# A change to a kernel

A Trainium2 kernel in Tile. Each change is traced through the code before it is run; then its result is given, and at the end why.

## The inputs

From the reference program:

~~~python
kernel_name = 'mk_gnn_resnorm_d2_gnn_r8_920a73'
~~~

The reference program's inputs, by name, type and shape:

~~~text
x: float32 [6250, 160]
src: int32 [200000]
dst: int32 [200000]
edge_attr_10: float32 [200000, 10]
edge_attr_4: float32 [200000, 4]
node_vec1: float32 [6250, 1]
L0_gnn_W1: float32 [64, 64]
L0_gnn_W2: float32 [32, 64]
L0_gnn_W3: float32 [64, 32]
L0_gnn_W4: float32 [32, 32]
L0_gnn_W5: float32 [32, 32]
L0_gnn_Ws: float32 [64, 64]
L0_gnn_Wv: float32 [32, 32]
L1_gnn_W_si0: float32 [64, 64]
L1_gnn_W_si1: float32 [32, 32]
L1_gnn_W_l1_0: float32 [64, 64]
L1_gnn_W_l1_1: float32 [32, 32]
L1_gnn_W_l2_00: float32 [64, 64]
L1_gnn_W_l2_10: float32 [32, 64]
L1_gnn_W_l2_01: float32 [64, 32]
L1_gnn_W_l2_11: float32 [32, 32]
L1_gnn_W_fc1: float32 [10, 100]
L1_gnn_W_fc2: float32 [100, 192]
~~~

## The kernel

This version passes the check below. Parts that the changes do not touch are left out, as marked.

~~~python
import math
from contextlib import ExitStack
import concourse.bass as bass
import concourse.tile as tile
from concourse import bass_isa, mybir
from concourse.bass import ds
from concourse.masks import make_identity
from concourse._compat import with_exitstack
F32 = mybir.dt.float32
BF16 = mybir.dt.bfloat16
I32 = mybir.dt.int32
AF = mybir.ActivationFunctionType
ALU = mybir.AluOpType
AX = mybir.AxisListType
PSUM = bass.MemoryType.PSUM
P = 128
N = 6250
E = 200000
D = 160
M0, M1 = 64, 32
J = 4
CH = P * J
NCH = -(-E // CH)
NB = -(-N // P)
EPS = 1e-5
UNROLL = 4
# ... lines 27 to 30 left out
LIN_S = 1.0 / math.sqrt(M0)
LIN_V = 1.0 / math.sqrt(M1)
FC_SCALE = math.sqrt(2.0) / math.sqrt(10.0) / math.sqrt(100.0)
L2_SCALE = 0.5 / math.sqrt(M0 + M1) / math.sqrt(16.0)
W = 32
NW = N + W + 2
HALF = 312
NWIN = HALF + 2 * (NCH - HALF)
WIDTHS = ((3, 32), (128, 16), (208, 24), (HALF, 32), (NCH, 24))
GRING = 8
PREPARE = 8
LEADS = 67
ROWS = 17
SIZES = (31, 31, 31, 31, 31, 31, 23, 23, 23, 19, 19, 19, 31, 31, 17)
COPIES = 8
LEAD = 3
def expected(node, sign):
    f = math.sqrt(min(1.0, node / N))
    return (E * f + sign * 5.0 * math.sqrt(E * f * (1.0 - f))) / CH
def opening(b):
    return max(0, math.floor(expected(P * b, -1.0)))
def closing(b):
    return min(NCH - 1, math.ceil(expected(P * (b + 1), 1.0)) - 1)
def interleaved():
    units, groups = HALF // 8, list(range(HALF, NCH, 4))
    order = []
    for u in range(units):
        order += range(8 * u, 8 * u + 8)
        while len(groups) > 3 and (17 - (len(groups) - 3) + 1) * units <= (u + 1) * 18:
            order += range(groups[0], min(groups.pop(0) + 4, NCH))
    for g in groups:
        order += range(g, min(g + 4, NCH))
    return order
ORDER = interleaved()
POS = {c: i for i, c in enumerate(ORDER)}
LATE = next(b for b in range(NB) if opening(b) >= HALF)
def closings():
    last = -3
    at = {}
    for i, b in sorted((max(POS[c] for c in range(opening(b), closing(b) + 1)), b) for b in range(NB)):
        last = at[b] = max(i, last + 3)
    return at
CLOSE = closings()
def floor_of(c):
    done = [b for b in range(NB) if CLOSE[b] < POS[c]]
    near = [b for b in done if (b >= LATE) == (c >= HALF)] or [b for b in done if b < LATE]
    return P * (max(near) + 1) if near else 0
def group(c):
    first = 0
    for n in SIZES:
        if c < first + n:
            return first, n
        first += n
def windows(c):
    return (c,) if c < HALF else (HALF + 2 * (c - HALF), HALF + 2 * (c - HALF) + 1)
def width(c):
    return next(w for end, w in WIDTHS if c < end)
@with_exitstack
def gnn_kernel(ctx: ExitStack, tc: tile.TileContext, x, src, dst, ea, sh, avec,
# ... lines 90 to 93 left out
    keep = ctx.enter_context(tc.tile_pool(name="keep", bufs=1))
    rel = keep.tile([P, NCH, J], F32, name="rel")
    srcs = keep.tile([P, NCH, J], I32, name="srcs")
    low = keep.tile([1, NWIN + 1], I32, name="low")
    fits = keep.tile([1, 1], I32, name="fits")
    ident = keep.tile([P, P], F32, name="ident")
    iota = keep.tile([P, W], F32, name="iota")
    early = keep.tile([P, 2, J, D], F32, name="early")
    ahead = {}
    with tc.manual_schedule(), tc.tile_pool(name="ends", bufs=1) as ep:
        dsts = ep.tile([P, NCH, J], I32, name="dsts")
        closed = ep.tile([1, NWIN], F32, name="closed")
        wide = ep.tile([1, NWIN], F32, name="wide")
        def fill(row, chunk, end, value):
            if chunk < end:
                nc.vector.memset(row[:, windows(chunk)[0]:windows(end - 1)[-1] + 1], float(value))
        begin = 0
        for c in range(1, NCH + 1):
            if c == NCH or floor_of(c) != floor_of(begin):
                fill(closed, begin, c, floor_of(begin))
                begin = c
        for (end, w), begin in zip(WIDTHS, (0,) + tuple(e for e, _ in WIDTHS)):
            fill(wide, begin, end, w)
        nc.scalar.dma_start(srcs, src)
        nc.sync.dma_start(dsts, dst)
        nc.gpsimd.iota(iota, pattern=[[1, W]], base=0, channel_multiplier=0,
                       allow_small_or_imprecise_dtypes=True)
        make_identity(nc, ident)
        ahead[0] = gathered(nc, early[:, 0], srcs, x, 0)
        nc.vector.tensor_copy(rel, dsts)
        mm = ep.tile([P, 2, NWIN], F32, name="mm")
# ... lines 125 to 127 left out
        for rows, wins, chunks in parts:
# ... lines 129 to 131 left out
        mx = ep.tile([P, 2, NWIN], F32, name="mx")
        nc.gpsimd.partition_all_reduce(mx.rearrange("p a c -> p (a c)"), mm.rearrange("p a c -> p (a c)"),
                                       P, bass_isa.ReduceOp.max)
        ahead[1] = gathered(nc, early[:, 1], srcs, x, 1)
        nc.vector.memset(low, 0)
        lowf = ep.tile([1, NWIN], F32, name="lowf")
        nc.vector.tensor_scalar(lowf, mx[0:1, 1, :], -1.0, 0.0, op0=ALU.mult, op1=ALU.max)
        nc.vector.tensor_scalar(low[:, 0:NWIN], lowf, float(N), None, op0=ALU.min)
        far = ep.tile([1, 5], F32, name="far")
        span = ep.tile([1, NWIN], F32, name="span")
# ... lines 142 to 146 left out
        nc.vector.tensor_add(closed, closed, mx[0:1, 1, :])
        nc.vector.tensor_reduce(far[:, 4:5], closed, AX.X, ALU.max)
        lim = ep.tile([1, 5], F32, name="lim")
        for i, v in enumerate((0, P * LATE, N + 1, 1, 1)):
            nc.vector.memset(lim[:, i:i + 1], float(v))
        nc.vector.tensor_tensor(far, far, lim, op=ALU.is_lt)
        nc.vector.tensor_reduce(fits, far, AX.X, ALU.min)
        for rows, wins, chunks in parts:
            n = chunks.stop - chunks.start
            nc.vector.tensor_tensor(rel[rows, chunks, :], rel[rows, chunks, :],
                                    mx[rows, 1, wins][:, :, None].to_broadcast([rows.stop - rows.start, n, J]),
                                    op=ALU.add)
    go = nc.values_load(fits[0:1, 0:1], min_val=0, max_val=1,
                        skip_runtime_bounds_check_because="a comparison's result")
    with tc.If(go > 0) as both:
        windowed(tc, x, srcs, rel, low, ident, iota, early, ahead, ea, sh, avec, *weights, out)
    with both.Else():
        general(tc, x, srcs, rel, dst, ea, sh, avec, *weights, out)
def gathered(nc, g, srcs, table, c):
    for j in range(J):
        nc.gpsimd.indirect_dma_start(out=g[:, j, :], out_offset=None, in_=table,
                                     in_offset=bass.IndirectOffsetOnAxis(ap=srcs[:, c, j:j + 1], axis=0))
    return g
@with_exitstack
def windowed(ctx: ExitStack, tc: tile.TileContext, x, srcs, rel, low, ident, iota, early, ahead, ea, sh, avec,
# ... lines 172 to 174 left out
    const = ctx.enter_context(tc.tile_pool(name="const", bufs=1))
    dram = ctx.enter_context(tc.tile_pool(name="dram", bufs=1, space=bass.MemoryType.DRAM))
    ytab = dram.tile([N, D], F32, name="ytab")
    btab = dram.tile([N, D], F32, name="btab")
    etab = dram.tile([ROWS, NCH * CH], F32, name="etab")
    acc = const.tile([P, 5, NW], F32, name="acc")
    bank = ctx.enter_context(tc.tile_pool(name="bank", bufs=1, space=PSUM)).tile([P, 512], F32, name="bank")
    ring = const.tile([P, 3, J, 4, W], F32, name="S")
    eps = const.tile([P, 1], F32, name="eps")
    nc.vector.memset(eps, EPS)
    zero = const.tile([P, 5], F32, name="zero")
    nc.vector.memset(zero, 0.0)
    a_sb = const.tile([P, NB], F32, name="a_sb")
    wb = const.tile([P, 5, D], F32, name="wb")
    wn = const.tile([P, 2 * D], F32, name="wn")
    wn2 = const.tile([M1, 2 * D], F32, name="wn2")
    wc = const.tile([P, 5, D], F32, name="wc")
    fc1 = const.tile([P, 100], F32, name="fc1")
    fc2 = const.tile([100, 192], F32, name="fc2")
    def clear(k):
        nc.scalar.activation(acc[:, k, :], zero[:, 0:1].to_broadcast([P, NW]), AF.Copy)
    def prepare(wp, wpp):
        nc.sync.dma_start(a_sb, avec)
        for w in (wb, wn, wn2, wc):
            nc.vector.memset(w, 0.0)
        for r in range(2):
            nc.sync.dma_start(fc1[64 * r:64 * r + 10, :], wfc1)
        nc.sync.dma_start(fc2, wfc2)
        wss = wp.tile([M0, M0], F32, name="wss")
        nc.sync.dma_start(wss, ws)
        wvs = wp.tile([M1, M1], F32, name="wvs")
        nc.sync.dma_start(wvs, wv)
        def product(name, wt, right, scale):
            k, m = wt.shape
            n = right.shape[1]
            ts = wp.tile([k, m], F32, name=name + "_t")
            nc.sync.dma_start(ts, wt)
            pp = wpp.tile([P, D], F32, name="ph")[:m, :n]
            nc.tensor.matmul(pp, ts, right, start=True, stop=True)
            r = wp.tile([m, n], F32, name=name + "_s")
            nc.scalar.activation(r, pp, AF.Copy, scale=scale)
            return r
        p1 = product("p1", w1t, wss, C0 * LIN_S)
        p2 = product("p2", w2t, wss, C0 * INV3 * LIN_S)
        p3 = product("p3", w3t, wvs, C1 * INV3 * LIN_V)
        p4 = product("p4", w4t, wvs, C1 * INV3 * LIN_V)
        p5 = product("p5", w5t, wvs, C1 * INV6 * LIN_V)
        def put(k, block, half, w, vec, sign=1.0):
            g, r = block, k
            cols = slice(0, M0) if vec is None else slice(M0 + M1 * vec, M0 + M1 * (vec + 1))
            nc.vector.tensor_scalar(wb[32 * r:32 * r + 32, g, cols], w[32 * half:32 * half + 32, :],
                                    sign, None, op0=ALU.mult)
        for half in range(2):
            put(0, half, half, p1, None)
            for i in range(3):
                put(i + 1, half, half, p3, i)
        for i in range(3):
            put(0, 2 + i, 0, p4, i)
            put(i + 1, 2 + i, 0, p2, None)
            put((i + 2) % 3 + 1, 2 + (i + 1) % 3, 0, p5, i)
            put((i + 1) % 3 + 1, 2 + (i + 2) % 3, 0, p5, i, -1.0)
        for o, (w_0, w_1) in enumerate(((wl10, wl11), (wsi0, wsi1))):
            nc.sync.dma_start(wn[0:M0, o * D:o * D + M0], w_0)
            for i in range(2):
# ... lines 239 to 256 left out
    def sums(layer, table, gp, hp):
        with ExitStack() as s:
            wp = s.enter_context(tc.tile_pool(name=f"w{layer}", bufs=2))
            np_ = s.enter_context(tc.tile_pool(name=f"n{layer}", bufs=2))
            if not layer:
                pn = s.enter_context(tc.tile_pool(name="pn", bufs=1, space=PSUM))
                up = s.enter_context(tc.tile_pool(name="up", bufs=1))
            pa = s.enter_context(tc.tile_pool(name=f"pa{layer}", bufs=3 if layer else 4, space=PSUM))
            if layer:
                xp = s.enter_context(tc.tile_pool(name="xp", bufs=1))
                ph_ = s.enter_context(tc.tile_pool(name="ph", bufs=1, space=PSUM))
                pp = s.enter_context(tc.tile_pool(name="pp", bufs=2, space=PSUM))
            s.enter_context(tc.manual_schedule())
            G, S, SH, ET, H, M, PA, AT, RAW = {}, {}, {}, {}, {}, {}, {}, {}, {}
            def load(c):
                if layer or c not in ahead:
                    G[c] = gathered(nc, gp.tile([P, J, D], F32, name="g"), srcs, table, c)
                else:
                    G[c] = ahead.pop(c)
                for first, n in GROUPS:
                    for q in range(4):
                        if POS[c] == fetched[first] + (q if POS[first] >= fetched[first] + 4 else 0):
                            attributes(first, n, q)
            def features(c):
                if c % 4:
                    return
                if POS[c] % 8 >= 4:
                    et = xp.tile([P, 2, CH], F32, name="et")
                else:
                    et = early.rearrange("p a j d -> p (a j d)")
                    et = et[:, :2 * CH].rearrange("p (s e) -> p s e", s=2)
                ET[c // 4] = et
                for i in range(2):
                    if c + 4 <= NCH:
                        nc.sync.dma_start(et[64 * i:64 * i + ROWS, :, :],
                                          etab[:, c * CH:(c + 4) * CH].rearrange("f (s i e) -> f s i e", s=2, i=2)[:, :, i, :])
                    else:
                        for k in range(c + i, NCH, 2):
                            nc.sync.dma_start(et[64 * i:64 * i + ROWS, (k - c) // 2, :], etab[:, k * CH:(k + 1) * CH])
            GROUPS = sorted({group(c) for c in range(NCH)}, key=lambda g: POS[g[0]])
            fetched, last = {}, -2
            for first, n in GROUPS:
                fetched[first] = max(0, POS[first] - 12, last + 2)
                last = POS[first]
            def attributes(first, n, q):
                if not q:
                    RAW[first] = hp.tile([P, 512], F32, name="raw")
                    nc.vector.memset(RAW[first], 0.0)
                nc.sync.dma_start(RAW[first][32 * q:32 * q + n, :],
                                  sh[first:first + n, 32 * q:32 * q + 32, :].rearrange("c p f -> c (p f)"))
            def turn(first):
                sht = SH[first] = hp.tile([P, 16, 32], F32, name="sh1" if first >= HALF else "sh0")
                nc.vector.transpose(sht, RAW.pop(first).rearrange("r (p f) -> r f p", f=16))
            def onehot(c):
                first = group(c)[0]
                if first == c:
                    turn(c)
                w = width(c)
                oh = bank[:, :J * W].rearrange("p (j n) -> p j n", n=W)
                nc.vector.tensor_tensor(oh[:, :, :w], iota[:, None, :w].to_broadcast([P, J, w]),
                                        rel[:, c, :, None].to_broadcast([P, J, w]), op=ALU.is_equal)
                S[c] = ring[:, POS[c] % 3]
                attr = SH[first][:, :, c - first].rearrange("p (j k) -> p j k", j=J)
                nc.vector.tensor_tensor(S[c][:, :, :, :w], oh[:, :, None, :w].to_broadcast([P, J, 4, w]),
                                        attr[:, :, :, None].to_broadcast([P, J, 4, w]), op=ALU.mult)
            def hidden(c):
                if c % 2 == 0:
                    ph = H["p"] = ph_.tile([100, 2, CH], F32, name="ph")
                    for i in range(min(2, NCH - c)):
                        g = 64 * i
                        nc.tensor.matmul(ph[:, i, :], fc1[g:g + 10, :], ET[c // 4][g:g + 10, c % 4 // 2, :],
                                         start=True, stop=True)
                H[c] = wp.tile([100, J, P], F32, name="h")
                nc.scalar.activation(H[c], H["p"][:, c % 2, :].rearrange("f (p j) -> f j p", j=J),
                                     AF.Relu, scale=FC_SCALE)
            def message(c):
                m = M[c] = wp.tile([P, J, 320], F32, name="m")
                h = H.pop(c)
                for q in range(0, J, 2):
                    pw = pp.tile([P, 2, 192], F32, name="pw")
                    for j in range(2):
                        nc.tensor.matmul(pw[:, j, :], h[:, q + j, :], fc2, start=True, stop=True)
                    y = G[c][:, q:q + 2, :]
                    mq = m[:, q:q + 2, :].rearrange("p j (a u) -> p j a u", a=2)
                    nc.vector.tensor_tensor(
                        mq[:, :, :, 0:64], pw[:, :, 0:128].rearrange("p j (a u) -> p j a u", a=2),
                        y[:, :, None, 0:64].to_broadcast([P, 2, 2, 64]), op=ALU.mult)
                    y1 = y[:, :, 64:160].rearrange("p j (d u) -> p j d u", d=3)
                    for a, w in ((0, 128), (1, 160)):
                        nc.vector.tensor_tensor(
                            mq[:, :, a, 64:160].rearrange("p j (d u) -> p j d u", d=3), y1,
                            pw[:, :, None, w:w + 32].to_broadcast([P, 2, 3, 32]), op=ALU.mult)
            def matmuls(c):
                one = S.pop(c)
                t = M.pop(c) if layer else G[c]
                n = t.shape[2]
                h = P // len(windows(c))
                PA[c] = [pa.tile([P, n + D], F32, name="ab") for w in windows(c)]
                for j in range(J):
                    for i, ab in enumerate(PA[c]):
                        nc.tensor.matmul(ab[:, :n], one[h * i:h * i + h, j, :, :], t[h * i:h * i + h, j, :],
                                         start=(j == 0), stop=(j == J - 1), skip_group_check=True)
                del G[c]
            def add(c):
                for w, ab in zip(windows(c), PA.pop(c)):
                    if w % 8 == 0:
                        n = min(8, NWIN - w)
                        _, AT[w // 8] = nc.values_load_multi_w_load_instructions(
                            low[0:1, w:w + n], engines=[mybir.EngineType.DVE], min_val=0, max_val=N,
                            skip_runtime_bounds_check_because="clamped on chip")
                    n = D * (layer + 1)
                    tr = ab[:, n:].rearrange("p (b f) -> p b f", f=W)
                    blocks = ab[:, :n].rearrange("p (l b f) -> p l b f", b=5, f=32)
                    if layer:
                        nc.vector.transpose(tr, blocks[:, 1])
                        nc.vector.transpose(tr[0:32], blocks[0:32, 0])
                    else:
                        nc.vector.transpose(tr, blocks[:, 0])
                    v = acc[:, :, ds(AT[w // 8][w % 8], width(c))]
                    nc.vector.tensor_tensor(v, v, tr[:, :, :width(c)], op=ALU.add)
            T = {}
            def rows(b):
                return min(P, N - b * P)
            def sent_rows(engine, b, to, from_):
                cut = LEADS if CLOSE[b] < NCH - 8 and rows(b) == P else rows(b)
                for part in (slice(0, cut), slice(cut, rows(b))):
                    if part.start < part.stop:
                        engine.dma_start(to[part], from_[part])
            def projected(name, pool, weights, b):
                r = rows(b)
                po = T[name, b] = pool.tile([P, D], F32, name=name)
                for g in range(5):
                    lhs = acc[:, g, b * P:b * P + r]
                    nc.tensor.matmul(po[:r], lhs, weights[:, g, :], start=(g == 0), stop=(g == 4))
            def deviation(b):
                r = rows(b)
                sd = T["sd", b] = np_.tile([P, 1], F32, name="sd")
                nc.scalar.activation(sd[:r], T["mv", b][:r, 1:2], AF.Sqrt, bias=eps[:r])
            def moments(b, z):
                r = rows(b)
                stats = np_.tile([P, 6], F32, name="stats")
                nc.vector.bn_stats(stats[:r], z[:r])
                mv = T["mv", b] = np_.tile([P, 2], F32, name="mv")
                nc.vector.bn_aggr(mv[:r], stats[:r])
            def normed(name, b):
                r = rows(b)
                rs = np_.tile([P, 1], F32, name="rs")
                nc.vector.reciprocal(rs[:r], T.pop(("sd", b))[:r])
                o = T[name, b] = T.pop(("z", b))
                nc.vector.tensor_scalar(o[:r], o[:r], T.pop(("mv", b))[:r, 0:1], rs[:r],
                                        op0=ALU.subtract, op1=ALU.mult)
            def rows_of(name, table, b):
                t = T[name, b] = np_.tile([P, D], F32, name=name)
                sent_rows(nc.sync, b, t, table[b * P:b * P + rows(b), :])
            def fetch(b):
                rows_of("xt", x, b)
            def project(b):
                projected("ph", pn, wb, b)
            def rectify(b):
                r = rows(b)
                rl = T["rl", b] = np_.tile([P, D], F32, name="rl")
                nc.scalar.activation(rl[:r], T.pop(("ph", b))[:r], AF.Relu)
                nc.scalar.activation(acc[:, :, b * P:b * P + r], zero[:, :, None].to_broadcast([P, 5, r]), AF.Copy)
            def residual(b):
                r = rows(b)
                z = T["z", b] = np_.tile([P, D], F32, name="z")
                nc.vector.scalar_tensor_tensor(z[:r], T.pop(("xt", b))[:r], 2.0, T.pop(("rl", b))[:r],
                                               op0=ALU.mult, op1=ALU.add)
                moments(b, z)
            def turned(b):
                r = rows(b)
                x1 = T["x1", b]
                xp = T["xp", b] = pn.tile([P, 2, P], F32, name="xp")
                nc.tensor.transpose(xp[:, 0, :r], x1[:r, 0:P], ident[:r, :r])
                nc.tensor.transpose(xp[:M1, 1, :r], x1[:r, P:D], ident[:r, :r])
            def kept(b):
                r = rows(b)
                xp = T.pop(("xp", b))
                xT = T["xT", b] = np_.tile([P, 2, P], F32, name="xT")
                nc.scalar.activation(xT[:, 0, :r], xp[:, 0, :r], AF.Copy)
                nc.scalar.activation(xT[:M1, 1, :r], xp[:M1, 1, :r], AF.Copy)
            def linear(b):
                r = rows(b)
                xT = T.pop(("xT", b))
                pl = T["pl", b] = pn.tile([P, 2 * D], F32, name="pl")
                nc.tensor.matmul(pl[:r], xT[:, 0, :r], wn, start=True, stop=False)
                nc.tensor.matmul(pl[:r], xT[:M1, 1, :r], wn2, start=False, stop=True)
            def written(b):
                r = rows(b)
                pl = T.pop(("pl", b))
                y = np_.tile([P, D], F32, name="y")
                nc.scalar.activation(y[:r], pl[:r, 0:D], AF.Copy, scale=a_sb[:r, b:b + 1])
                sent_rows(nc.scalar, b, ytab[b * P:b * P + r, :], y)
                base = np_.tile([P, D], F32, name="base")
                nc.vector.scalar_tensor_tensor(base[:r], pl[:r, D:2 * D], a_sb[:r, b:b + 1], T.pop(("x1", b))[:r],
                                               op0=ALU.mult, op1=ALU.add)
                sent_rows(nc.sync, b, btab[b * P:b * P + r, :], base)
            def fetch_base(b):
                rows_of("base", btab, b)
            def project_last(b):
                r = rows(b)
                po = T["po", b] = bank[:, J * W:J * W + D]
                for g in range(5):
                    lhs = acc[:, g, b * P:b * P + r]
                    nc.tensor.matmul(po[:r], lhs, wc[:, g, :], start=(g == 0), stop=(g == 4))
            def residual_last(b):
                r = rows(b)
                z = T["z", b] = np_.tile([P, D], F32, name="z")
                nc.vector.scalar_tensor_tensor(z[:r], T.pop(("po", b))[:r], a_sb[:r, b:b + 1],
                                               T.pop(("base", b))[:r], op0=ALU.mult, op1=ALU.add)
                moments(b, z)
            def sent(b):
                normed("o", b)
                sent_rows(nc.sync, b, out[b * P:b * P + rows(b), :], T.pop(("o", b)))
            if layer:
                stages = [(load, 0), (features, -LEAD), (onehot, 1), (hidden, 1), (add, 4), (message, 2), (matmuls, 3)]
                parts = [(fetch_base, 3), (project_last, 5), (residual_last, 6), (deviation, 7), (sent, 8)]
            else:
                stages = [(load, 0), (onehot, 1), (add, 3), (matmuls, 2)]
                parts = [(fetch, 4), (project, 6), (rectify, 7), (residual, 8), (deviation, 9),
                         (lambda b: normed("x1", b), 10), (turned, 11), (kept, 12), (linear, 13), (written, 14)]
            for t in range(max(CLOSE.values()) + 16):
                if layer and not t:
                    features(ORDER[0])
                for f, lag in stages:
                    if 0 <= t - lag < NCH:
                        f(ORDER[t - lag])
                for f, lag in reversed(parts):
                    for b in range(NB):
                        if CLOSE[b] == t - lag:
                            f(b)
                if not layer:
                    for k in range(2 * t, min(2 * t + 2, 5)):
                        clear(k)
                if not layer and t >= 2 * PREPARE and t % 32 == 0 and t // 32 <= COPIES:
                    part = slice((t // 32 - 1) * (NCH * CH // COPIES), t // 32 * (NCH * CH // COPIES))
                    nc.sync.dma_start(etab[0:10, part], ea[:, part])
                    nc.sync.dma_start(etab[10:ROWS, part], ea[0:ROWS - 10, part])
                if not layer and t == PREPARE:
                    prepare(up, pn)
    with tc.tile_pool(name="g", bufs=GRING) as gp, tc.tile_pool(name="sh", bufs=1) as hp:
        sums(0, x, gp, hp)
        sums(1, ytab, gp, hp)
@with_exitstack
def general(ctx: ExitStack, tc: tile.TileContext, x, srcs, rel, dst, ea, sh, avec,
# ... lines 502 to 504 left out
    const = ctx.enter_context(tc.tile_pool(name="any_const", bufs=1))
    dram = ctx.enter_context(tc.tile_pool(name="any_dram", bufs=1, space=bass.MemoryType.DRAM))
    ytab = dram.tile([N, D], F32, name="ytab")
    dsts = rel.bitcast(I32)
    nc.sync.dma_start(dsts, dst)
    a_sb = const.tile([P, NB], F32, name="a_sb")
    nc.sync.dma_start(a_sb, avec)
    ident = const.tile([P, P], F32, name="ident")
    make_identity(nc, ident)
    iota = const.tile([P, P], F32, name="iota")
    nc.gpsimd.iota(iota, pattern=[[1, P]], base=0, channel_multiplier=0,
                   allow_small_or_imprecise_dtypes=True)
    blk = const.tile([P, NB], F32, name="blk")
    nc.gpsimd.iota(blk, pattern=[[P, NB]], base=0, channel_multiplier=0,
                   allow_small_or_imprecise_dtypes=True)
    zl = const.tile([P, P], BF16, name="zl")
    nc.vector.memset(zl, 0.0)
    zr = const.tile([P, 512], BF16, name="zr")
    nc.vector.memset(zr, 0.0)
    eps = const.tile([P, 1], F32, name="eps")
    nc.vector.memset(eps, EPS)
    bnd = const.tile([1, 2, NB], I32, name="bnd")
    with tc.tile_pool(name="any_rng", bufs=1) as rp, tc.tile_pool(name="any_rngp", bufs=1, space=PSUM) as rpp:
        dstf = rp.tile([P, NCH, J], F32, name="dstf")
        nc.vector.tensor_copy(dstf, dsts)
        mm = rp.tile([P, 2, NCH], F32, name="mm")
        nc.vector.tensor_reduce(mm[:, 0, :], dstf, AX.X, ALU.max)
        nc.vector.tensor_reduce(mm[:, 1, :], dstf, AX.X, ALU.min)
        nc.vector.tensor_scalar(mm[:, 1, :], mm[:, 1, :], -1.0, None, op0=ALU.mult)
        mx = rp.tile([P, 2, NCH], F32, name="mx")
        nc.gpsimd.partition_all_reduce(mx.rearrange("p a c -> p (a c)"), mm.rearrange("p a c -> p (a c)"),
                                       P, bass_isa.ReduceOp.max)
        ends = rp.tile([P, 2], F32, name="ends")
# ... lines 538 to 540 left out
        cs = rp.tile([P, 2, NCH], F32, name="cs")
# ... lines 542 to 544 left out
        t = rp.tile([P, NCH], F32, name="t")
        nc.vector.tensor_scalar(t, mx[:, 1, :], ends[:, 1:2], None, op0=ALU.is_gt)
        touch = rp.tile([P, NCH], F32, name="touch")
        nc.vector.scalar_tensor_tensor(touch, mx[:, 0, :], ends[:, 0:1], t, op0=ALU.is_ge, op1=ALU.mult)
        nc.vector.tensor_mul(cs, cs, touch[:, None, :].to_broadcast([P, 2, NCH]))
        far = rp.tile([P, 2], F32, name="far")
        nc.vector.tensor_reduce(far, cs, AX.X, ALU.max)
        st = rp.tile([P, 2], F32, name="st")
# ... lines 553 to 556 left out
        for i in range(2):
            pt = rpp.tile([1, P], F32, name="pt")
            nc.tensor.transpose(pt, st[:, i:i + 1], ident)
            nc.vector.tensor_copy(bnd[:, i, :], pt[:, :NB])
    wb = const.tile([P, 5, D], F32, name="wb")
    nc.vector.memset(wb, 0.0)
    wn = const.tile([P, 2 * D], F32, name="wn")
    nc.vector.memset(wn, 0.0)
    wn2 = const.tile([M1, 2 * D], F32, name="wn2")
    nc.vector.memset(wn2, 0.0)
    wc = const.tile([P, 4, D], F32, name="wc")
    nc.vector.memset(wc, 0.0)
    fc1 = const.tile([10, 100], F32, name="fc1")
    nc.scalar.dma_start(fc1, wfc1)
    fc2 = const.tile([100, 192], F32, name="fc2")
    nc.scalar.dma_start(fc2, wfc2)
    with tc.tile_pool(name="any_wp", bufs=1) as wp, tc.tile_pool(name="any_wpp", bufs=2, space=PSUM) as wpp:
        wss = wp.tile([M0, M0], F32, name="wss")
        nc.sync.dma_start(wss, ws)
        wvs = wp.tile([M1, M1], F32, name="wvs")
        nc.sync.dma_start(wvs, wv)
        def product(name, wt, right, scale):
            k, m = wt.shape
            n = right.shape[1]
            ts = wp.tile([k, m], F32, name=name + "_t")
            nc.sync.dma_start(ts, wt)
            pp = wpp.tile([m, n], F32, name="pp")
            nc.tensor.matmul(pp, ts, right, start=True, stop=True)
            r = wp.tile([m, n], F32, name=name + "_s")
            nc.scalar.activation(r, pp, AF.Copy, scale=scale)
            return r
# ... lines 588 to 591 left out
        p5 = product("p5", w5t, wvs, C1 * INV6 * LIN_V)
        def put(k, block, half, w, vec, sign=1.0):
            g, r = divmod(5 * k + block, 4)
            cols = slice(0, M0) if vec is None else slice(M0 + M1 * vec, M0 + M1 * (vec + 1))
            nc.vector.tensor_scalar(wb[32 * r:32 * r + 32, g, cols], w[32 * half:32 * half + 32, :],
                                    sign, None, op0=ALU.mult)
        for half in range(2):
# ... lines 599 to 614 left out
        nc.vector.tensor_scalar(wn2, wn2, LIN_V, None, op0=ALU.mult)
        def place(block, half, w, vec):
            g, r = divmod(block, 4)
            cols = slice(0, M0) if vec is None else slice(M0 + M1 * vec, M0 + M1 * (vec + 1))
            nc.scalar.dma_start(wc[32 * r:32 * r + 32, g, cols], w[32 * half:32 * half + 32, :])
        for half in range(2):
# ... lines 621 to 633 left out
    base = const.tile([P, NB, D], F32, name="base")
    def sums(layer, table, acc):
        width = acc.shape[2]
        banks = -(-width // 512)
        with ExitStack() as s:
            pipe_pool = s.enter_context(tc.tile_pool(name=f"any_pipe{layer}", bufs=1))
            work = s.enter_context(tc.tile_pool(name=f"any_work{layer}", bufs=3))
            ps_acc = s.enter_context(tc.tile_pool(name=f"any_psa{layer}", bufs=1, space=PSUM))
            ps_w = s.enter_context(tc.tile_pool(name=f"any_psw{layer}", bufs=2, space=PSUM)) if layer else None
            with tc.For_i(0, NB, 1) as b:
# ... lines 644 to 647 left out
                ids = work.tile([P, P], F32, name="ids", bufs=1)
                first = work.tile([P, 1], F32, name="first", bufs=1)
                nc.vector.tensor_copy(first, blk[:, ds(b, 1)])
                nc.vector.tensor_scalar(ids, iota, first, None, op0=ALU.add)
                ps = ps_acc.tile([P, banks, 512], F32, name="ps")
                for k in range(banks):
                    nc.tensor.matmul(ps[:, k, :], zl, zr, start=True, stop=False, skip_group_check=True)
                def chunk(i):
                    return nc.s_assert_within(lo + i, 0, NCH - 1,
                                              skip_runtime_bounds_check_because="lo + n is at most NCH")
                def load(pipe, i):
                    c = chunk(i)
                    idx = pipe.intermediate_tile([P, J], I32, name="idx")
                    nc.gpsimd.tensor_copy(idx, srcs[:, ds(c, 1), :].rearrange("p a j -> p (a j)"))
                    g = [pipe.intermediate_tile([P, D], F32, name=f"g{j}") for j in range(J)]
                    for j in range(J):
                        nc.gpsimd.indirect_dma_start(
                            out=g[j], out_offset=None, in_=table,
                            in_offset=bass.IndirectOffsetOnAxis(ap=idx[:, j:j + 1], axis=0))
                    s4 = pipe.intermediate_tile([P, J, 4], F32, name="s4")
                    nc.sync.dma_start(s4.rearrange("p j k -> p (j k)"),
                                      sh[ds(c, 1), :, :].rearrange("c p f -> p (c f)"))
                    r = (idx, s4, *g)
                    if layer:
                        et = pipe.intermediate_tile([10, CH], F32, name="et")
                        nc.sync.dma_start(et, ea[:, ds(c * CH, CH)])
                        r = (et,) + r
                    return r
                def compute(pipe, i, r):
# ... lines 677 to 680 left out
                    df = work.tile([P, J], F32, name="df")
                    nc.vector.tensor_copy(df, dsts[:, ds(c, 1), :].rearrange("p a j -> p (a j)"))
                    if layer:
                        ph = ps_w.tile([100, CH], F32, name="ph")
                        nc.tensor.matmul(ph, fc1, et, start=True, stop=True)
                        h = work.tile([100, CH], F32, name="h", bufs=2)
                        nc.scalar.activation(h, ph, AF.Relu, scale=FC_SCALE)
                        hv = h.rearrange("f (p j) -> f j p", j=J)
                    for j in range(J):
                        oh = work.tile([P, P], F32, name="oh")
                        nc.vector.tensor_scalar(oh, ids, df[:, j:j + 1], None, op0=ALU.is_equal)
                        os = work.tile([P, 4, P], F32, name="os")
# ... lines 693 to 696 left out
                        if layer:
                            pw = ps_w.tile([P, 192], F32, name="pw")
# ... lines 699 to 719 left out
    def messages(pw, y, work):
        m = work.tile([P, 384], F32, name="m")
        blocks = m[:, 160:384].rearrange("p (a f) -> p a f", f=32)
        y1 = y[:, M0:].rearrange("p (d u) -> p d u", d=3)
        nc.vector.tensor_mul(m[:, 0:64], pw[:, 0:64], y[:, 0:64])
        nc.vector.tensor_mul(m[:, 64:160].rearrange("p (d u) -> p d u", d=3), y1,
                             pw[:, None, 128:160].to_broadcast([P, 3, 32]))
        nc.vector.tensor_mul(blocks[:, 2:5:2, :], pw[:, 64:128].rearrange("p (a f) -> p a f", a=2),
                             y[:, 0:64].rearrange("p (a f) -> p a f", a=2))
        nc.vector.tensor_mul(blocks[:, 0:7:3, :], y1, pw[:, None, 160:192].to_broadcast([P, 3, 32]))
        return m
    def norm(o, z, rows, pool):
        stats = pool.tile([P, 6], F32, name="stats")
        nc.vector.bn_stats(stats[:rows], z)
        mv = pool.tile([P, 2], F32, name="mv")
        nc.vector.bn_aggr(mv[:rows], stats[:rows])
        sd = pool.tile([P, 1], F32, name="sd")
        nc.scalar.activation(sd[:rows], mv[:rows, 1:2], AF.Sqrt, bias=eps[:rows])
        rs = pool.tile([P, 1], F32, name="rs")
        nc.vector.reciprocal(rs[:rows], sd[:rows])
        nc.vector.tensor_scalar(o, z, mv[:rows, 0:1], rs[:rows], op0=ALU.subtract, op1=ALU.mult)
    with tc.tile_pool(name="any_acc0p", bufs=1) as ap0:
        acc = ap0.tile([P, NB, 4 * D], F32, name="acc0")
        sums(0, x, acc)
        with tc.tile_pool(name="any_n0", bufs=3) as np_, tc.tile_pool(name="any_n0t", bufs=1, space=PSUM) as pt, \
                tc.tile_pool(name="any_n0m", bufs=2, space=PSUM) as pm:
            for b in range(NB):
                r = min(P, N - b * P)
                xt = np_.tile([P, D], F32, name="xt")
                nc.sync.dma_start(xt[:r], x[b * P:b * P + r, :])
                tp = pt.tile([P, 5, P], F32, name="tp")
                for g in range(5):
                    nc.tensor.transpose(tp[:, g, :], acc[:, b, g * P:(g + 1) * P], ident)
                at = np_.tile([P, 5, P], F32, name="at")
                nc.vector.tensor_copy(at[:, 0:2, :], tp[:, 0:2, :])
                nc.scalar.activation(at[:, 2:5, :], tp[:, 2:5, :], AF.Copy)
                ph = pm.tile([P, D], F32, name="ph")
                for g in range(5):
                    nc.tensor.matmul(ph, at[:, g, :], wb[:, g, :], start=(g == 0), stop=(g == 4))
                rl = np_.tile([P, D], F32, name="rl")
                nc.scalar.activation(rl, ph, AF.Relu)
                z = np_.tile([P, D], F32, name="z")
                nc.vector.scalar_tensor_tensor(z[:r], xt[:r], 2.0, rl[:r], op0=ALU.mult, op1=ALU.add)
                x1 = np_.tile([P, D], F32, name="x1")
                norm(x1[:r], z[:r], r, np_)
                xp = pt.tile([P, 2, P], F32, name="xp")
                nc.tensor.transpose(xp[:, 0, :r], x1[:r, 0:P], ident[:r, :r])
                nc.tensor.transpose(xp[:M1, 1, :r], x1[:r, P:D], ident[:r, :r])
                xT = np_.tile([P, 2, P], F32, name="xT")
                nc.scalar.activation(xT[:, 0, :r], xp[:, 0, :r], AF.Copy)
                nc.vector.tensor_copy(xT[:M1, 1, :r], xp[:M1, 1, :r])
                pl = pm.tile([P, 2 * D], F32, name="pl")
                nc.tensor.matmul(pl[:r], xT[:, 0, :r], wn, start=True, stop=False)
                nc.tensor.matmul(pl[:r], xT[:M1, 1, :r], wn2, start=False, stop=True)
                y = np_.tile([P, D], F32, name="y")
# ... lines 775 to 778 left out
    with tc.tile_pool(name="any_acc1p", bufs=1) as ap1:
        acc = ap1.tile([P, NB, 448], F32, name="acc1")
        sums(1, ytab, acc)
        with tc.tile_pool(name="any_n1", bufs=3) as np_, tc.tile_pool(name="any_n1t", bufs=2, space=PSUM) as pt, \
                tc.tile_pool(name="any_n1m", bufs=2, space=PSUM) as pm:
            for b in range(NB):
                r = min(P, N - b * P)
                tp = pt.tile([P, 4, P], F32, name="tp")
                at = np_.tile([P, 4, P], F32, name="at")
# ... lines 788 to 793 left out
                po = pm.tile([P, D], F32, name="po")
# ... lines 795 to 797 left out
                z = np_.tile([P, D], F32, name="z")
                nc.vector.scalar_tensor_tensor(z[:r], po[:r], a_sb[:r, b:b + 1], base[:r, b, :],
                                               op0=ALU.mult, op1=ALU.add)
                o = np_.tile([P, D], F32, name="o")
                norm(o[:r], z[:r], r, np_)
                nc.sync.dma_start(out[b * P:b * P + r, :], o[:r])
def kernel(**inputs):
# ... lines 805 to 809 left out
    def by_component(v):
        return np.concatenate([v[:, :M0], v[:, M0:].reshape(N, M1, 3).transpose(0, 2, 1).reshape(N, 3 * M1)], 1)
    def padded(v, rows, value=0):
        return np.concatenate([v, np.full((rows - v.shape[0],) + v.shape[1:], value, v.dtype)], 0)
    def ends(v, value):
        return padded(v, ep, value).reshape(NCH, P, J).transpose(1, 0, 2)
# ... lines 816 to 832 left out
    args = [nc.dram_tensor(f"in_{k}", v.shape, mybir.dt.from_np(v.dtype), kind="ExternalInput").ap()
            for k, v in arrays.items()]
    args.append(nc.dram_tensor("out_0", (N, D), F32, kind="ExternalOutput").ap())
# ... lines 836 to 841 left out
~~~

## The check

Each version is built for the chip and then run in the instruction-level simulator with its race detector on. The run must end, and the outputs must be finite and agree with the reference within bounds. A version can fail by a data race, a semaphore race, a deadlock, NaN or inf, wrong values, a read of memory that it has not written, or a refusal by the build. The simulator fills memory that was never written with NaN and refuses most reads of bytes that still belong to an earlier tile. Tile gives a tile its slot at its first write; tiles of one tag take their slots in the order in which the code first writes them, while other ready work may be reordered; a deadlock over slots is found when the kernel is built.

## Change 1, to the kernel above

~~~diff
--- before.py
+++ after.py
@@ -36,12 +36,12 @@
 NW = N + W + 2
 HALF = 312
 NWIN = HALF + 2 * (NCH - HALF)
-WIDTHS = ((3, 32), (128, 16), (208, 24), (HALF, 32), (NCH, 24))
+WIDTHS = ((4, 32), (128, 16), (208, 24), (HALF, 32), (NCH, 24))
 GRING = 8
 PREPARE = 8
-LEADS = 67
+LEADS = 94
 ROWS = 17
-SIZES = (31, 31, 31, 31, 31, 31, 23, 23, 23, 19, 19, 19, 31, 31, 17)
+STEP = 30
 COPIES = 8
 LEAD = 3
 def expected(node, sign):
@@ -76,11 +76,9 @@
     near = [b for b in done if (b >= LATE) == (c >= HALF)] or [b for b in done if b < LATE]
     return P * (max(near) + 1) if near else 0
 def group(c):
-    first = 0
-    for n in SIZES:
-        if c < first + n:
-            return first, n
-        first += n
+    begin, end = (0, HALF) if c < HALF else (HALF, NCH)
+    first = c - (c - begin) % STEP
+    return first, 31 if end - first >= STEP else next(n for n in (17, 19, 23, 29, 31) if n >= end - first)
 def windows(c):
     return (c,) if c < HALF else (HALF + 2 * (c - HALF), HALF + 2 * (c - HALF) + 1)
 def width(c):
@@ -179,7 +177,7 @@
     etab = dram.tile([ROWS, NCH * CH], F32, name="etab")
     acc = const.tile([P, 5, NW], F32, name="acc")
     bank = ctx.enter_context(tc.tile_pool(name="bank", bufs=1, space=PSUM)).tile([P, 512], F32, name="bank")
-    ring = const.tile([P, 3, J, 4, W], F32, name="S")
+    ring = const.tile([P, 2, 2, J, 4, W], F32, name="S")
     eps = const.tile([P, 1], F32, name="eps")
     nc.vector.memset(eps, EPS)
     zero = const.tile([P, 5], F32, name="zero")
@@ -261,18 +259,20 @@
             if not layer:
                 pn = s.enter_context(tc.tile_pool(name="pn", bufs=1, space=PSUM))
                 up = s.enter_context(tc.tile_pool(name="up", bufs=1))
-            pa = s.enter_context(tc.tile_pool(name=f"pa{layer}", bufs=3 if layer else 4, space=PSUM))
+            pa = s.enter_context(tc.tile_pool(name=f"pa{layer}", bufs=3 if layer else 2, space=PSUM))
             if layer:
                 xp = s.enter_context(tc.tile_pool(name="xp", bufs=1))
                 ph_ = s.enter_context(tc.tile_pool(name="ph", bufs=1, space=PSUM))
-                pp = s.enter_context(tc.tile_pool(name="pp", bufs=2, space=PSUM))
+                pp = s.enter_context(tc.tile_pool(name="pp", bufs=1, space=PSUM))
             s.enter_context(tc.manual_schedule())
-            G, S, SH, ET, H, M, PA, AT, RAW = {}, {}, {}, {}, {}, {}, {}, {}, {}
+            G, S, SH, ET, H, M, PA, AT, RAW, GP = {}, {}, {}, {}, {}, {}, {}, {}, {}, {}
             def load(c):
+                i, half = divmod(POS[c], 2)
+                if not half:
+                    GP[i] = early if not layer and c in ahead else gp.tile([P, 2, J, D], F32, name="g")
+                G[c] = GP[i][:, half]
                 if layer or c not in ahead:
-                    G[c] = gathered(nc, gp.tile([P, J, D], F32, name="g"), srcs, table, c)
-                else:
-                    G[c] = ahead.pop(c)
+                    gathered(nc, G[c], srcs, table, c)
                 for first, n in GROUPS:
                     for q in range(4):
                         if POS[c] == fetched[first] + (q if POS[first] >= fetched[first] + 4 else 0):
@@ -294,9 +294,9 @@
                         for k in range(c + i, NCH, 2):
                             nc.sync.dma_start(et[64 * i:64 * i + ROWS, (k - c) // 2, :], etab[:, k * CH:(k + 1) * CH])
             GROUPS = sorted({group(c) for c in range(NCH)}, key=lambda g: POS[g[0]])
-            fetched, last = {}, -2
+            fetched, last = {}, -4
             for first, n in GROUPS:
-                fetched[first] = max(0, POS[first] - 12, last + 2)
+                fetched[first] = max(0, POS[first] - 12, last + 4)
                 last = POS[first]
             def attributes(first, n, q):
                 if not q:
@@ -305,20 +305,27 @@
                 nc.sync.dma_start(RAW[first][32 * q:32 * q + n, :],
                                   sh[first:first + n, 32 * q:32 * q + 32, :].rearrange("c p f -> c (p f)"))
             def turn(first):
-                sht = SH[first] = hp.tile([P, 16, 32], F32, name="sh1" if first >= HALF else "sh0")
-                nc.vector.transpose(sht, RAW.pop(first).rearrange("r (p f) -> r f p", f=16))
+                sht = SH[first] = hp.tile([P, 32, 16], F32, name="sh1" if first >= HALF else "sh0")
+                nc.vector.transpose(sht.rearrange("p c f -> p f c"), RAW.pop(first).rearrange("r (p f) -> r f p", f=16))
             def onehot(c):
+                if POS[c] % 2:
+                    return
+                n = min(2, NCH - c)
                 first = group(c)[0]
                 if first == c:
                     turn(c)
                 w = width(c)
-                oh = bank[:, :J * W].rearrange("p (j n) -> p j n", n=W)
-                nc.vector.tensor_tensor(oh[:, :, :w], iota[:, None, :w].to_broadcast([P, J, w]),
-                                        rel[:, c, :, None].to_broadcast([P, J, w]), op=ALU.is_equal)
-                S[c] = ring[:, POS[c] % 3]
-                attr = SH[first][:, :, c - first].rearrange("p (j k) -> p j k", j=J)
-                nc.vector.tensor_tensor(S[c][:, :, :, :w], oh[:, :, None, :w].to_broadcast([P, J, 4, w]),
-                                        attr[:, :, :, None].to_broadcast([P, J, 4, w]), op=ALU.mult)
+                oh = bank[:, :n * J * W].rearrange("p (j n) -> p j n", n=W)
+                nc.vector.tensor_tensor(oh[:, :, :w], iota[:, None, :w].to_broadcast([P, n * J, w]),
+                                        rel[:, c:c + n, :].rearrange("p c j -> p (c j)")[:, :, None].to_broadcast([P, n * J, w]),
+                                        op=ALU.is_equal)
+                pair = ring[:, POS[c] // 2 % 2]
+                for i in range(n):
+                    S[c + i] = pair[:, i]
+                attr = SH[first][:, c - first:c - first + n, :].rearrange("p c (j k) -> p (c j) k", k=4)
+                nc.vector.tensor_tensor(pair.rearrange("p c j k n -> p (c j) k n")[:, :n * J, :, :w],
+                                        oh[:, :, None, :w].to_broadcast([P, n * J, 4, w]),
+                                        attr[:, :, :, None].to_broadcast([P, n * J, 4, w]), op=ALU.mult)
             def hidden(c):
                 if c % 2 == 0:
                     ph = H["p"] = ph_.tile([100, 2, CH], F32, name="ph")
@@ -332,46 +339,66 @@
             def message(c):
                 m = M[c] = wp.tile([P, J, 320], F32, name="m")
                 h = H.pop(c)
-                for q in range(0, J, 2):
-                    pw = pp.tile([P, 2, 192], F32, name="pw")
-                    for j in range(2):
-                        nc.tensor.matmul(pw[:, j, :], h[:, q + j, :], fc2, start=True, stop=True)
-                    y = G[c][:, q:q + 2, :]
-                    mq = m[:, q:q + 2, :].rearrange("p j (a u) -> p j a u", a=2)
+                pw = pp.tile([P, J, 256], F32, name="pw")
+                for j in range(J):
+                    nc.tensor.matmul(pw[:, j, 0:192], h[:, j, :], fc2, start=True, stop=True)
+                y = G[c]
+                mq = m.rearrange("p j (a u) -> p j a u", a=2)
+                nc.vector.tensor_tensor(
+                    mq[:, :, :, 0:64], pw[:, :, 0:128].rearrange("p j (a u) -> p j a u", a=2),
+                    y[:, :, None, 0:64].to_broadcast([P, J, 2, 64]), op=ALU.mult)
+                y1 = y[:, :, 64:160].rearrange("p j (d u) -> p j d u", d=3)
+                for a, w in ((0, 128), (1, 160)):
                     nc.vector.tensor_tensor(
-                        mq[:, :, :, 0:64], pw[:, :, 0:128].rearrange("p j (a u) -> p j a u", a=2),
-                        y[:, :, None, 0:64].to_broadcast([P, 2, 2, 64]), op=ALU.mult)
-                    y1 = y[:, :, 64:160].rearrange("p j (d u) -> p j d u", d=3)
-                    for a, w in ((0, 128), (1, 160)):
-                        nc.vector.tensor_tensor(
-                            mq[:, :, a, 64:160].rearrange("p j (d u) -> p j d u", d=3), y1,
-                            pw[:, :, None, w:w + 32].to_broadcast([P, 2, 3, 32]), op=ALU.mult)
+                        mq[:, :, a, 64:160].rearrange("p j (d u) -> p j d u", d=3), y1,
+                        pw[:, :, None, w:w + 32].to_broadcast([P, J, 3, 32]), op=ALU.mult)
+            def unit(c):
+                if layer or c >= HALF:
+                    return [c]
+                return [c - 1, c] if POS[c] % 2 else []
             def matmuls(c):
-                one = S.pop(c)
-                t = M.pop(c) if layer else G[c]
-                n = t.shape[2]
+                chunks = unit(c)
+                if not chunks:
+                    return
+                n = D * (layer + 1)
                 h = P // len(windows(c))
-                PA[c] = [pa.tile([P, n + D], F32, name="ab") for w in windows(c)]
-                for j in range(J):
-                    for i, ab in enumerate(PA[c]):
-                        nc.tensor.matmul(ab[:, :n], one[h * i:h * i + h, j, :, :], t[h * i:h * i + h, j, :],
-                                         start=(j == 0), stop=(j == J - 1), skip_group_check=True)
-                del G[c]
+                if layer:
+                    PA[c] = [pa.tile([P, n + D], F32, name="ab") for w in windows(c)]
+                else:
+                    both = PA["unit", c] = pa.tile([P, 2, 512], F32, name="ab")
+                    PA[c] = [both[:, i, :n + D] for i in range(2)]
+                    rows = GP[POS[c] // 2][:, :, :, 0:1] if len(chunks) > 1 else G[c][:, None, :, 0:1]
+                    nc.tensor.matmul(both[:, 0, n + D:n + D + J * len(chunks)], S[chunks[0]][:, 0, :, :],
+                                     rows.rearrange("p a j o -> p (a j o)"), start=True, stop=True, skip_group_check=True)
+                for j in range(J * len(chunks)):
+                    k = chunks[j // J]
+                    t = M[k] if layer else G[k]
+                    for i, ab in enumerate(PA[c] if len(chunks) == 1 else [PA[c][j // J]]):
+                        nc.tensor.matmul(ab[:, :n], S[k][h * i:h * i + h, j % J, :, :], t[h * i:h * i + h, j % J, :],
+                                         start=(j % J == 0), stop=(j % J == J - 1), skip_group_check=True)
+                for k in chunks:
+                    del G[k], S[k]
+                    M.pop(k, None)
             def add(c):
-                for w, ab in zip(windows(c), PA.pop(c)):
+                chunks = unit(c)
+                if not chunks:
+                    return
+                wins = [w for k in chunks for w in windows(k)]
+                if not layer:
+                    both = PA.pop(("unit", c))
+                    nc.vector.transpose(both[:, :, D:2 * D], both[:, :, 0:D])
+                for w, ab in zip(wins, PA.pop(c)):
                     if w % 8 == 0:
                         n = min(8, NWIN - w)
                         _, AT[w // 8] = nc.values_load_multi_w_load_instructions(
                             low[0:1, w:w + n], engines=[mybir.EngineType.DVE], min_val=0, max_val=N,
                             skip_runtime_bounds_check_because="clamped on chip")
                     n = D * (layer + 1)
-                    tr = ab[:, n:].rearrange("p (b f) -> p b f", f=W)
-                    blocks = ab[:, :n].rearrange("p (l b f) -> p l b f", b=5, f=32)
+                    tr = ab[:, n:n + D].rearrange("p (b f) -> p b f", f=W)
                     if layer:
+                        blocks = ab[:, :n].rearrange("p (l b f) -> p l b f", b=5, f=32)
                         nc.vector.transpose(tr, blocks[:, 1])
                         nc.vector.transpose(tr[0:32], blocks[0:32, 0])
-                    else:
-                        nc.vector.transpose(tr, blocks[:, 0])
                     v = acc[:, :, ds(AT[w // 8][w % 8], width(c))]
                     nc.vector.tensor_tensor(v, v, tr[:, :, :width(c)], op=ALU.add)
             T = {}
@@ -455,7 +482,7 @@
                 rows_of("base", btab, b)
             def project_last(b):
                 r = rows(b)
-                po = T["po", b] = bank[:, J * W:J * W + D]
+                po = T["po", b] = bank[:, 2 * J * W:2 * J * W + D]
                 for g in range(5):
                     lhs = acc[:, g, b * P:b * P + r]
                     nc.tensor.matmul(po[:r], lhs, wc[:, g, :], start=(g == 0), stop=(g == 4))
@@ -469,7 +496,7 @@
                 normed("o", b)
                 sent_rows(nc.sync, b, out[b * P:b * P + rows(b), :], T.pop(("o", b)))
             if layer:
-                stages = [(load, 0), (features, -LEAD), (onehot, 1), (hidden, 1), (add, 4), (message, 2), (matmuls, 3)]
+                stages = [(load, 0), (features, -LEAD), (onehot, 2), (hidden, 1), (add, 4), (message, 2), (matmuls, 3)]
                 parts = [(fetch_base, 3), (project_last, 5), (residual_last, 6), (deviation, 7), (sent, 8)]
             else:
                 stages = [(load, 0), (onehot, 1), (add, 3), (matmuls, 2)]
@@ -494,7 +521,7 @@
                     nc.sync.dma_start(etab[10:ROWS, part], ea[0:ROWS - 10, part])
                 if not layer and t == PREPARE:
                     prepare(up, pn)
-    with tc.tile_pool(name="g", bufs=GRING) as gp, tc.tile_pool(name="sh", bufs=1) as hp:
+    with tc.tile_pool(name="g", bufs=GRING // 2) as gp, tc.tile_pool(name="sh", bufs=1) as hp:
         sums(0, x, gp, hp)
         sums(1, ytab, gp, hp)
 @with_exitstack
~~~

### Trace

1. The hunks, in order.
 - Constants: first width boundary 3 to 4, `LEADS` 67 to 94, `SIZES` replaced by `STEP = 30`.
 - `group(c)`: computed from `STEP`, so it sets which `sh` rows are loaded.
 - `ring`: `[P,3,J,4,W]` to `[P,2,2,J,4,W]`.
 - Pools: layer 0 `pa` bufs 4 to 2, `pp` bufs 2 to 1.
 - `load`: tag `g` now holds pairs, with `GP` and `early`.
 - `fetched`: spacing 2 to 4.
 - `turn`: `SH` tile becomes `[P,32,16]`, with a strided transpose output.
 - `onehot`: two chunks per call, using `bank` columns 0 to 255.
 - `message`: one `pw` of `[P,J,256]`.
 - `unit`, `matmuls`, `add`: two chunks per `[P,2,512]` tile in layer 0, plus an added matmul.
 - `project_last`: `bank` columns 256 to 415.
 - Layer 1 `onehot` lag 1 to 2; `g` bufs 4.

2. Do pairs stay aligned? NCH is 391, HALF 312, NWIN 470. `interleaved` emits runs of 8 and groups of 4; the short group 388..390 is among the three left to the end. Hence even c has even POS, and c+1 follows it. At c=390, `n = min(2, NCH - c)` is 1. Width boundaries 4, 128, 208 and 312 are even, so one `width(c)` serves a pair. Group firsts 0, 30, ..., 300 and 312, 342, 372 are even, so no pair straddles a group.

3. Do the `sh` reads stay in range? Group 300 has 12 chunks and takes n=17, rows 300..316. Group 342 takes 31, rows 342..372. Group 372 has exactly 19, rows 372..390, the last row. Partitions `32*q + n` stay at or below 127.

4. Can a new `raw` (one buffer) be asked for before the old one is turned? `fetched` is at least last+4, while `turn` runs at POS+1 (layer 0) or POS+2 (layer 1). By hand:
 - POS[0]=0 gives fetched 0.
 - POS[312]=24 gives 12.
 - POS[30]=34 gives 28, with quarters at 28..31.
 - The closest pair is POS[342]=174 and POS[150]=182: fetched 178, quarters 178..181, turn at 183 or 184.
 - POS[270]=330 and POS[372]=340: fetched 334, quarters 334..337.

 Every quarter precedes its turn, and every turn precedes the next memset.

5. Does the transposed layout agree with its reader? Input block f is `[r, p]`; the output is `sht[p, c, f]` seen as `p f c`, so `sht[p, c, f]` holds row c's attribute f of edge row p. The reader takes `[:, c-first:c-first+n, :]` as `(c j) k`: c steps 16 and j steps 4 with J=4, so the merge is exact. The memset zeroes the rows the DMAs do not fill.

6. Does a matmul read unwritten `ring` columns? It reads all 128 columns, while `onehot` writes `:w` of each 32. Chunks 0..3 now have width 32 and sit at POS 0..3, which are exactly both ring slots times both halves. All 32 columns are therefore written once before narrower chunks arrive; later stale columns are finite and land in rows that `tr[:, :, :width(c)]` omits. Closed by `(4, 32)`.

7. Is a ring slot overwritten too soon? In layer 0, pair p is written at t=2p+1, read last at 2p+3, and rewritten at 2p+5. In layer 1 these are 2p+2, 2p+4 and 2p+6. Reads come first in program order, and Tile tracks the overlap.

8. PSUM banks (the Trainium skill gives 8 of 2 KiB per partition). Layer 0: `bank` 1, `pn` tags ph, xp, pl 3, `pa` 2×2 = 4, total 8. Layer 1: `bank` 1, `pa` 3, `ph` 2, `pp` 2, total 8. In `pw`, j=1 covers columns 256..447 of bank 0 and j=2 starts bank 1, so no matmul crosses a bank. `oh` ends at 256, where `po` begins. DVE and PE share `bank`, but it is one tile, and Tile orders same-bank accesses of different engines.

9. SBUF space is tight, so it is added in bytes for layer 1, each tile rounded up to 32:
 - keep 20224
 - acc 125696
 - other const, with ring 8192, 18624
 - g 4×5120 = 20480
 - raw, sh0, sh1 6144
 - h and m 14336
 - n1 2816
 - et 4096

 The sum is 212416. The Trainium skill puts usable space near 208 KiB, about 212,800, so about 400 bytes remain. Left-out lines of `prepare` belong to layer 0, whose `up` pool is closed by then. Layer 0 has no h, m or et: its visible n0 tiles take about 8.9 KB, leaving room for `up`. It fits on the printed tiles.

10. Added matmul: `both[:, 0, 320:328]` from `S[chunks[0]][:, 0, :, :]` and `rows`. The tile is 512 wide, so it is inside bank 0 and beyond the `tr` columns 160..319. `rows` reads column 0 of each gathered row, in both halves for a pair. Its `start=True` clears bank 0's bits, but it is issued before any accumulation, and the next matmul with `j % J == 0` starts anew. Does the rearrange `(a j o)` merge? a steps 640 = 4×160 and o has size one; how the builder treats a trailing unit dim is not shown, though the same file folds a unit dim in `"c p f -> p (c f)"`.

11. For c at or above HALF, the two half-row matmuls write `both[:, 0]` and `both[:, 1]`, which are different banks. That meets the Trainium skill's PSUM rule that different row tiles must not write one bank together. For c below HALF, chunk c-1 accumulates in half 0 and c in half 1, and `wins = [c-1, c]` zips in that order.

12. Does `add` read what exists? `both[:, :, D:2 * D]` takes the transpose of columns 0..159 of both halves, all written. 160 is five blocks of 32, so no block straddles halves. An even c below HALF is now added at POS+4; `project` is at CLOSE+6 and `rectify` at CLOSE+7, so closing order holds. `clear` ends at t=2, before the first add at t=4. `AT` is loaded at w%8==0, the first member of its pair.

13. `early` and `g`: in layer 0, c=0 sets `GP[0] = early` and c=1 takes half 1, both gathered in `gnn_kernel`; c=2 onwards allocates. In layer 1 `if layer` gathers all into `gp` tiles, and `early` serves `features`. Pair i is last read by 2i+4 and its slot is needed at 2i+8. Single-buffered `pw` is consumed inside `message`. Layer 0 `add` precedes `matmuls` within a trip, so two `ab` tiles cause no cycle.

14. `LEADS = 94` splits 128 rows into 94 and 34, both non-empty and disjoint.

15. Forecast: no fault follows from the printed lines. The riskiest new access is the full-width matmul read of the two-slot `ring`, closed by the first four chunks' width of 32. What remains is the SBUF margin of about 400 bytes and the unit-dim rearrange. A pass is expected.

Verdict before the run: it passes the check (chance of passing: 85 in 100).

### Result

The version passed the check. It also gave the right result on a Trainium2 chip.

## Why change 1 passed

A near version deadlocked:

~~~text
DeadlockException: Deadlock detected!
Tile raw_12697 (needed by I-12698, InstMemset from kernel.py::304) is waiting for a slot of tag 'raw' (without tag= or offset=, a tile's tag is its name) of pool 'sh' (bufs=1); all of that tag's slots are held by raw_12171.
Tile g_12947 (needed by I-12950, InstDMACopy from kernel.py::165) is waiting for a slot of tag 'g' (without tag= or offset=, a tile's tag is its name) of pool 'g' (bufs=4); all of that tag's slots are held by g_12613, g_12684, g_12763, g_12868.
[cut]
~~~

From that version to this one:

~~~diff
--- before.py
+++ after.py
@@ -295,7 +295,7 @@
                             nc.sync.dma_start(et[64 * i:64 * i + ROWS, (k - c) // 2, :], etab[:, k * CH:(k + 1) * CH])
             GROUPS = sorted({group(c) for c in range(NCH)}, key=lambda g: POS[g[0]])
-            fetched, last = {}, -2
+            fetched, last = {}, -4
             for first, n in GROUPS:
-                fetched[first] = max(0, POS[first] - 12, last + 2)
+                fetched[first] = max(0, POS[first] - 12, last + 4)
                 last = POS[first]
             def attributes(first, n, q):
~~~

The weak point is the single `raw` slot. This change moves layer 1's `onehot` to lag 2, so `turn`, whose transpose is the last use of `raw`, runs at POS+2, while `load` (lag 0) stands earlier in `stages` and calls `attributes` first in the same trip. `fetched[first] = max(0, POS[first] - 12, last + 4)` keeps the next memset at least two trips behind that turn.

The near version had `last + 2`. POS[312] = 24 and POS[30] = 34, so it fetches group 30 at max(22, 26) = 26, the trip of group 312's layer 1 turn. The memset of the new `raw` then precedes, on the Vector engine, the transpose that frees the old one. The message shows this: `raw_12697`, needed by an `InstMemset`, waits for a slot held by `raw_12171`. The pair is likely groups 30 and 312; the message does not name them. The wait on `g` likely follows: in layer 1 the last reads of a pair are the Vector multiplies of `message`, which stand behind the stuck memset, so no pair is freed.

Layer 0 turns at POS+1, which `last + 2` clears. The original kernel kept lag 1 in both layers, which protected it. The rule, a slot is freed only after its last use, comes from the message and the stated slot rules. `last + 4` puts the three tight fetches at 28, 178 and 334, after the turns at 26, 176 and 332.

The trace in hindsight. The forecast was right. Step 4 decided it: it set `fetched` against turns at POS+1 and POS+2 and computed 28, 178 and 334, all correct; it left unsaid that `load` precedes `onehot` in a trip. One false number: step 9's "visible n0 tiles take about 8.9 KB"; they sum to 4352 bytes, times two buffers 8704. The layer 1 sum of 212416, with about 400 bytes left, recounts correctly. Step 9's room for `up` rested partly on left-out lines of `prepare`, and step 10's `(a j o)` rearrange on an unknown of the builder; the pass settles that both build.

To carry over. When a consumer stage is moved to a later lag and its input has one buffer, recompute the earliest refill of that buffer against the new trip of its last read, counting the order of stages within a trip.
